# A change to a kernel

A Trainium2 kernel in raw Bass for eight cores. Each change is traced through the code before it is run; then its result is given, and at the end why.

## The inputs

From the reference program:

~~~python
kernel_name = 'mk_vit_tower_d1_tok_img768_r4_cf57db'
~~~

The reference program's inputs, by name, type and shape, before any split over the cores:

~~~text
x: float32 [32, 96, 96, 3]
L0_tok_W: float32 [768, 192]
L0_tok_b: float32 [192]
L0_tok_emb_table: float32 [38, 192]
L0_attn_w_qkv: float32 [576, 192]
L0_attn_w_proj: float32 [192, 192]
L0_attn_b_proj: float32 [192]
L0_ffn_ln1_g: float32 [192]
L0_ffn_ln1_b: float32 [192]
L0_ffn_in_proj_w: float32 [576, 192]
L0_ffn_in_proj_b: float32 [576]
L0_ffn_out_proj_w: float32 [192, 192]
L0_ffn_out_proj_b: float32 [192]
L0_ffn_ln2_g: float32 [192]
L0_ffn_ln2_b: float32 [192]
L0_ffn_router_w: float32 [8, 192]
L0_ffn_router_b: float32 [8]
L0_ffn_w1: float32 [8, 192, 768]
L0_ffn_b1: float32 [8, 768]
L0_ffn_w2: float32 [8, 768, 192]
L0_ffn_b2: float32 [8, 192]
~~~

## The kernel

This version passes the check below. Parts that the changes do not touch are left out, as marked.

~~~python
from contextlib import ExitStack
import numpy as np
import concourse.bass as bass
from concourse import mybir
F32 = mybir.dt.float32
ALU = mybir.AluOpType
ACT = mybir.ActivationFunctionType
AX = mybir.AxisListType
CORES, IMAGES, GRID, PATCH, D = 8, 32, 6, 16, 192
OWN = IMAGES // CORES
OTHERS = IMAGES - OWN
NPATCH = GRID * GRID
TOK = NPATCH + 1
S = TOK + 1
# ... lines 15 to 18 left out
KB = D // 2
OT = 2
PER = OWN // OT
OR = PER * S
XT = 8
XR = OTHERS * NPATCH // XT
# ... lines 25 to 30 stand in the diff
NU = H // HU
NG = NU // 2
R = HU * S
UW = 64
# ... lines 35 to 40 stand in the diff
SHIFT = 13.0 / ALPHA / BETA
STEP = 0.25 * ALPHA * BETA
GROUPS = 4
E, DFF = 8, 768
FC = DFF // 128
EU = E * FC
RING = 12
H_BANKS = 6
# ... lines 49 to 60 stand in the diff
BIG = 3.0e38
CHUNK_TILES = 2
CHUNK_IMAGES = CHUNK_TILES * XR // NPATCH
CHUNKS = [(0, OWN, 0, OT)] + [(OWN + i * CHUNK_IMAGES, CHUNK_IMAGES, OT + i * CHUNK_TILES, CHUNK_TILES)
# ... lines 65 to 69 left out
HALF_ROWS = [slice(0, 64), slice(64, 128)]
# ... lines 71 to 86 left out
C_HEAD = C_W + 1
# ... lines 88 to 92 left out
def build(nc, pat_own, pat_oth, w_tok, pos, b_tok, consts, wqk1, wv1, wproj1, bproj1, wqk2, bq2, bk2, wv2, bv2,
          wproj2, bproj2, affine, affine2, router, b_router, w1, w2, b1, b2, pick, out):
    with ExitStack() as ctx:
        embedding = ExitStack()
        scoring = ExitStack()
        def sb(name, shape, stack=ctx):
            return stack.enter_context(nc.sbuf_tensor(f"{name}_sb", shape, F32))
        def sem(name):
            return ctx.enter_context(nc.semaphore(name))
        def sems(name, n):
            return [sem(f"{name}{i}") for i in range(n)]
# ... lines 104 to 109 left out
        embedding.close()
        X = [sb(f"x_{s}", [128, NP, S]) for s in range(OWN)]
        V = [sb(f"v_{s}", [128, NP, S]) for s in range(OWN)]
# ... lines 113 to 120 stand in the diff
        kt = sb("kt", [128, NG, KEY_IMAGES, HALVES, S], scoring)
        xt = sb("xt", [KB, 2, COLS], scoring)
        ex = sb("ex", [R, UNITS, S], scoring)
        scoring_end = nc.sbuf_base
        scoring.close()
        w2t = sb("w2t", [128, E, FC * D])
        nt = sb("nt", [KB, OT, NG, OR])
# ... lines 128 to 131 left out
        xd = sb("xd", [OR, OT, KC, 2, 64])
        hacc = sb("hacc", [OR, OT, D])
        stat2 = sb("stat2", [OR, OT, 6])
        mv2 = sb("mv2", [OR, OT, 2])
        ve2, veu = sb("ve2", [OR, OT]), sb("veu", [OR, OT])
        rs2, rsu = sb("rs2", [OR, OT]), sb("rsu", [OR, OT])
# ... lines 138 to 146 stand in the diff
        top2 = sb("top2", [OR, OT, 8])
        lrep = sb("lrep", [OR, OT, 2 * E])
        chosen = sb("chosen", [OR, OT, E])
        pe8 = sb("pe8", [OR, OT, E])
        psel = sb("psel", [OR, OT, E])
        psum1 = sb("psum1", [OR, OT])
        pinv1 = sb("pinv1", [OR, OT])
        cmb = sb("cmb", [OR, OT, E])
        yt = sb("yt", [128, KC, OWN_COLS])
        outs = sb("outs", [OR, OT, D])
# ... lines 157 to 165 left out
        wcol = cst[0:R, C_W:C_W + 1]
        sel = [cst[0:R, C_SEL + SUM_ROWS - (b + 1) * HU:C_SEL + 2 * SUM_ROWS - (b + 1) * HU] for b in range(len(BATCHES))]
        head = [cst[:, C_HEAD + h:C_HEAD + h + 1] for h in range(HU)]
        minus_half = cst[:, C_HALF:C_HALF + 1]
# ... lines 170 to 183 stand in the diff
        br = sb("br", [OR, E])
        b1t = sb("b1t", [128, E, FC])
        b2t = sb("b2t", [128, D])
        pickt = sb("pickt", [128, E, 128])
# ... lines 188 to 207 left out
        ps = ctx.enter_context(nc.psum_tensor("ps", [128, 8, 512], F32))
        bank = [ps[:, i, :] for i in range(8)]
# ... lines 210 to 215 left out
        chain_bank = [bank[0:4], bank[4:8]]
# ... lines 217 to 219 left out
        spread_bank = [bank[2], bank[5], bank[6]]
        h_bank, y_bank, out_bank = [bank[i] for i in (0, 1, 3, 4, 2, 5)], bank[7], [bank[4], bank[0]]
# ... lines 222 to 225 left out
        out_done = sem("out_done")
        idle_ready = sem("idle_ready")
        pos_ready, zeroed, zeroed2, cls_done = sems("pos_ready", 2), sem("zeroed"), sem("zeroed2"), sem("cls_done")
        dve_step = sem("dve_step")
        var2_done, veps2_done, rstd2_done = sems("var2_done", OT), sems("veps2_done", OT), sems("rstd2_done", OT)
        vepsu_done, rstdu_done = sems("vepsu_done", OT), sems("rstdu_done", OT)
        var_done, veps_done, rstd_done = sem("var_done"), sem("veps_done"), sem("rstd_done")
        emb_ps, h_done, xn_done, xt_ps, xt_sb = sem("emb_ps"), sem("h_done"), sem("xn_done"), sem("xt_ps"), sem("xt_sb")
        qk_ps, qk_sb = sem("qk_ps"), sem("qk_sb")
        sc_ps, sub_done, exp_done, rz_done, en_done, cs_ps = (sem("sc_ps"), sem("sub_done"), sem("exp_done"), sem("rz_done"),
                                                              sem("en_done"), sem("cs_ps"))
        an_done, at_ps, at_sb, gram_ps, gram_sb = sem("an_done"), sem("at_ps"), sem("at_sb"), sem("gram_ps"), sem("gram_sb")
        v_ps, v_sb, u_ps, u_sb = sem("v_ps"), sem("v_sb"), sem("u_ps"), sem("u_sb")
        diag_done, spread_ps, cinv_done = sem("diag_done"), sem("spread_ps"), sem("cinv_done")
        x_done, half_ps, r_done, vw_done = (sems("x_done", OWN), sems("half_ps", OWN), sems("r_done", OWN),
                                            sems("vw_done", OWN))
        zeroed3 = sem("zeroed3")
        bias_ps, bias_sb = sem("bias_ps"), sem("bias_sb")
        nt_ps, nt_sb, proj_ps = sem("nt_ps"), sem("nt_sb"), sem("proj_ps")
        hown_b, h2_done, u_done, ub_done, xn2_done = sem("hown_b"), sem("h2_done"), sem("u_done"), sem("ub_done"), sem("xn2_done")
        x2_ps, x2_sb, qk2_ps, qk2_sb0, qk2_sb1 = sem("x2_ps"), sem("x2_sb"), sem("qk2_ps"), sem("qk2_sb0"), sem("qk2_sb1")
        v2_ps, v2_sb = sems("v2_ps", OT), sem("v2_sb")
        sc2_ps, sub2_done, exp2_done, an2_done = sem("sc2_ps"), sem("sub2_done"), sem("exp2_done"), sem("an2_done")
        at2_ps, at2_sb, ot_ps, ot_sb, mix_ps = (sem("at2_ps"), sem("at2_sb"), sem("ot_ps"),
                                                          sem("ot_sb"), sem("mix_ps"))
        xp_done, xm_n, xm_ps, xm_sb, router_ps, lsh_done, pe8_done = (sem("xp_done"), sem("xm_n"), sem("xm_ps"), sem("xm_sb"),
                                                                      sem("router_ps"), sem("lsh_done"), sem("pe8_done"))
        cmb_done, cmbt_ps, cmbt_sb, cb_ps, cb_sb0, cb_sb1 = (sem("cmb_done"), sem("cmbt_ps"), sem("cmbt_sb"), sem("cb_ps"),
                                                             sem("cb_sb0"), sem("cb_sb1"))
        h_ps, gelu_done, hc_done, down_done, yt_sb, yo_ps, outs_done = (
# ... lines 256 to 262 stand in the diff
        class Steps:
            def __init__(self, eng, sem_):
                self.eng, self.sem, self.n = eng, sem_, 0
            def done(self, ins):
                self.n += 1
# ... lines 268 to 273 stand in the diff
            return ap.unsqueeze(2).to_broadcast([ap.shape[0], ap.shape[1], n])
        def pairs(b):
            return b[0:HP, 0:NP * S].rearrange("p (a n) -> p a n", n=S)
        def images_of(t):
            return range(t * PER, (t + 1) * PER)
        def unit_view(b, n, w=S):
            return b[0:R, 0:n * w].rearrange("p (a n) -> p a n", n=w)
# ... lines 281 to 287 left out
        LAG = 1
        SEQUENCE = []
        for k in range(2 * ITERS + LAG):
# ... lines 291 to 303 stand in the diff
                    chain(t, k)
        def run_experts(units, down, chain):
# ... lines 306 to 313 stand in the diff
                down(BLOCKS[-1])
        def run(order, steps):
            for step in order:
                steps[step[0]](int(step[1:]))
        @block.sync
        def _(sp):
            for piece in range(PIECES):
                ks = slice(piece * PC // PIECES, (piece + 1) * PC // PIECES)
                sp.dma_start(wtok[:, ks, :], w_tok[:, ks, :]).then_inc(tok_in[piece], 16)
                sp.dma_start(pt_own[:, 0, ks, :], pat_own[:, 0, ks, :]).then_inc(tok_in[piece], 16)
            sp.dma_start(pt_own[:, 1, :, :], pat_own[:, 1, :, :]).then_inc(patches_in[1], 16)
            sp.dma_start(posb[:, 0, :], pos[:, 0, :]).then_inc(pos_in[0], 16)
            sp.dma_start(btok[:, 0, :], b_tok[:, 0, :]).then_inc(pos_in[0], 16)
            for t in range(XT):
                sp.dma_start(pt_oth[:, t, :, :], pat_oth[t]).then_inc(patches_in[OT + t], 16)
                if t == 0:
                    sp.dma_start(cst[:, :], consts).then_inc(consts_in, 16)
                    sp.dma_start(posb[:, 1:3, :], pos[:, 1:3, :]).then_inc(pos_in[1], 16)
                    sp.dma_start(btok[:, 1:3, :], b_tok[:, 1:3, :]).then_inc(pos_in[1], 16)
                if t == 1:
                    for k, (lo, hi) in enumerate([(0, KB), (KB, D)]):
                        sp.dma_start(wqk[0][k][:, :, :], wqk1[lo:hi, :, :]).then_inc(qk1_in, 16)
            for k, (lo, hi) in enumerate([(0, KB), (KB, D)]):
                sp.dma_start(wv[0][k][:, :], wv1[lo:hi, :]).then_inc(attn1_in, 16)
            sp.dma_start(wproj[0][:, :, :], wproj1).then_inc(attn1_in, 16)
            sp.dma_start(bproj[0][:, :], bproj1).then_inc(attn1_in, 16)
            for k, (lo, hi) in enumerate([(0, KB), (KB, D)]):
                sp.dma_start(wqk[1][k][:, :, :], wqk2[lo:hi, :, :]).then_inc(attn2_in, 16)
                sp.dma_start(wv[1][k][:, :], wv2[lo:hi, :]).then_inc(attn2_in, 16)
            for dst, src in ((bq[:, :, :], bq2), (bk[:, :], bk2), (bv[:, :, :], bv2), (wproj[1][:, :, :], wproj2),
                             (bproj[1][:, :], bproj2), (aff[:, :], affine)):
                sp.dma_start(dst, src).then_inc(attn2_in, 16)
            for dst, src in ((aff2[:, :], affine2), (wr[:, :, :], router), (br[:, :], b_router),
                             (b1t[:, :, :], b1), (b2t[:, :], b2), (pickt[:, :, :], pick)):
                sp.dma_start(dst, src).then_inc(moe_in, 16)
            for e in range(E):
                sp.dma_start(w1t[:, e, :, :, :], w1[e]).then_inc(w1_in, 16)
            sp.wait_ge(cs_ps, len(BATCHES))
            for e in range(E):
                if e == 0:
                    for s in range(OWN):
                        sp.wait_ge(x_done[s], ITERS + 1)
                elif e % 2 == 0:
                    sp.wait_ge((h2_done, x2_ps, sc2_ps)[e // 2 - 1], OT)
# ... lines 358 to 365 stand in the diff
            mm = nc.tensor.matmul
            def tr(dst, src, n):
                return nc.tensor.transpose(dst, src, ident[0:n, 0:n])
            def keep_busy(free_bank, n):
                for _ in range(n):
                    mm(free_bank[:, 0:128], idle[:, 0:128], idle[:, 0:128], start=True, stop=True)
# ... lines 372 to 376 left out
            def embed(i):
# ... lines 378 to 382 left out
                for k in range(PC):
                    if i == 0 and k % (PC // PIECES) == 0:
                        pe.wait_ge(tok_in[k // (PC // PIECES)], 32)
                    src = pt_own[:, i, k, :] if i < OT else pt_oth[:, i - OT, k, :]
# ... lines 387 to 397 left out
            def qk(chunk):
# ... lines 399 to 404 left out
                for g in range(NG):
                    if chunk >= 1:
                        pe.wait_ge(qk_sb, (chunk - 1) * QK_PIECES + (g + 1) * GROUP_PIECES)
                    for kind in range(2):
                        dst = qk_bank[g][:, kind * width:(kind + 1) * width]
# ... lines 410 to 441 left out
            def own_v(half):
# ... lines 443 to 445 left out
                for i in range(PER):
                    s = half * PER + i
                    dst = qk_bank[half][0:S, i * D:(i + 1) * D]
                    tok = slice(s * S, (s + 1) * S)
# ... lines 450 to 452 left out
            def own_gram(s):
# ... lines 454 to 461 left out
                for h in range(H):
                    p, rows = h // 2, slice(h % 2 * 64, h % 2 * 64 + S)
                    last = mm(emb_bank[s % 2][rows, p * S:(p + 1) * S], at[:, s, h, :], at[:, s, h, :], start=True, stop=True)
                last.then_inc(gram_ps, 1)
            def own_u(i):
# ... lines 467 to 469 left out
                for h in range(H):
                    p, rows = h // 2, slice(h % 2 * 64, h % 2 * 64 + S)
# ... lines 472 to 484 left out
            def half_step(s, k):
                n = k // 2
                if k % 2 == 0:
                    pe.wait_ge(x_done[s], n + 1)
                    left, right = X[s], X[s]
                else:
                    pe.wait_ge(vw_done[s], 2 * (n + 1))
                    left, right = V[s], W[s]
                for h in range(H):
                    p, half, rows = h // 2, HALF_ROWS[h % 2], slice(h % 2 * 64, h % 2 * 64 + S)
# ... lines 495 to 509 stand in the diff
                C = chain_bank[t]
                tok = slice(t * OR, (t + 1) * OR)
                images = range(t * PER, (t + 1) * PER)
# ... lines 513 to 520 stand in the diff
                    for s in images:
                        pe.wait_ge(x_done[s], ITERS + 1)
                    for s in images:
                        for p in range(NP):
                            g, j = p // 3, p % 3
                            c = g * OR + s % PER * S
                            last = mm(C[0][j * 32:(j + 1) * 32, c:c + S], ubd[0:64 + S, s, p, :], X[s][0:64 + S, p, :], start=True, stop=True)
                    last.then_inc(nt_ps, 1)
                if k == 1:
                    pe.wait_ge(nt_sb, t + 1)
                    project(nt, 0, t, C[1][0:OR, 0:D]).then_inc(proj_ps, 1)
                if k == 3:
                    pe.wait_ge(xn2_done, t + 1)
                    features(t, C[0]).then_inc(x2_ps, 1)
                if k == 4:
# ... lines 536 to 538 left out
                    for g in range(NG):
                        if t == g == 0:
                            pe.wait_ge(bias_sb, 1)
                        for kind in range(2):
                            dst = C[2 + g][:, kind * OR:(kind + 1) * OR]
# ... lines 544 to 546 left out
                if k == 5:
                    for g, ready in enumerate((qk2_sb0, qk2_sb1)):
                        pe.wait_ge(ready, (HALVES + HU) * (t + 1))
# ... lines 550 to 559 left out
                if k == 6:
                    for s in images:
                        pe.wait_ge(an2_done, s + 1)
                        for i in range(NU):
                            last = tr(at2_bank(t, s)[0:TOK, i * R:(i + 1) * R], an[:, s, i, 0:TOK], R)
                        last.then_inc(at2_ps, 1)
# ... lines 566 to 582 stand in the diff
                    for c in range(KC):
                        last = tr(C[1][:, c * OR:(c + 1) * OR], xd[:, t, c, :, :].rearrange("p i n -> p (i n)"), OR)
                    last.then_inc(xm_ps, 1)
                if k == 10:
                    pe.wait_ge(xm_sb, KC * (t + 1))
# ... lines 588 to 603 stand in the diff
                for j in range(units.start, units.stop, 2):
                    e, f = j // FC, j % FC
                    if j == 0:
                        pe.wait_ge(w1_in, 16 * E)
                    if j == FIRST_BLOCK + 4:
                        pe.wait_ge(cb_sb0, 1)
                        pe.wait_ge(cb_sb1, 1)
                    elif j >= 4:
# ... lines 612 to 618 stand in the diff
            def down(units):
# ... lines 620 to 633 stand in the diff
            def inverse(t, k):
                for s in images_of(t):
                    half_step(s, k)
                if t == 0 and k < 2:
                    own_u(2 + k)
            def busy_chain(t, k):
                keep_busy(bank[3], FILL.get((t, k), 0))
                chain(t, k)
            run_sequence(inverse, busy_chain)
            run_experts(hidden, down, busy_chain)
            for t in range(OT):
                pe.wait_ge(yt_sb, t + 1)
                tok = slice(t * OR, (t + 1) * OR)
                for c in range(KC):
                    last = mm(out_bank[t][0:OR, c * 64:(c + 1) * 64], yt[:, c, tok], stack, start=True, stop=True)
                last.then_inc(yo_ps, 1)
        @block.scalar
        def _(act):
            def copy(dst, src, scale=1.0):
                return nc.scalar.activation(dst, src, ACT.Copy, scale=scale)
            def turned(i):
                act.wait_ge(xt_ps, i + 1)
                m = TILE_ROWS[i]
                copy(xt[:, :, cols(i)], tr_bank[0:KB, 0:256].rearrange("p (k n) -> p k n", k=2)[:, :, 0:m]).then_inc(xt_sb, 1)
            def qk(chunk):
# ... lines 659 to 666 left out
                for g in range(NG):
                    act.wait_ge(qk_ps, chunk * NG + g + 1)
                    keys, queries = [qk_bank[g][:, i * width:(i + 1) * width].rearrange("p (b n) -> p b n", b=n) for i in range(2)]
                    for half, rows in enumerate(HALF_ROWS):
                        place = key_image(first)
                        copy(kt[rows, g, place:place + n, half, toks[0]:toks[1]], keys[rows]).then_inc(qk_sb, 1)
                    for h in range(HU):
                        copy(qm[:, g, first:first + n, h, toks[0]:toks[1]], queries, head[h]).then_inc(qk_sb, 1)
# ... lines 675 to 686 left out
            def inverse(t, k):
# ... lines 688 to 698 left out
            def chain(t, k):
                C = chain_bank[t]
                tok = slice(t * OR, (t + 1) * OR)
                images = slice(t * PER, (t + 1) * PER)
                if k == 0:
                    act.wait_ge(nt_ps, t + 1)
                    copy(nt[:, t, :, :], C[0][0:KB, 0:NG * OR].rearrange("p (g n) -> p g n", g=NG)).then_inc(nt_sb, 1)
# ... lines 706 to 711 left out
                if k == 4:
# ... lines 713 to 719 left out
                    for h in range(HU):
                        nc.scalar.activation(qm2[:, 0, images, h, :], queries, ACT.Identity, bias=bq[:, 0, h:h + 1], scale=head[h])\
                            .then_inc(qk2_sb0, 1)
                if k == 5:
                    act.wait_ge(sub2_done, t + 1)
# ... lines 725 to 750 stand in the diff
                        spread_copy(copy, i).then_inc(cb_sb0, 1)
            def gelu(units):
                for j in units:
                    e, f = j // FC, j % FC
# ... lines 755 to 774 stand in the diff
            st = Steps(dve, dve_step)
            def front(i):
                m = TILE_ROWS[i]
# ... lines 778 to 784 left out
                VE.tensor_tensor(h, emb_bank[i % 2][0:m, 0:D], posb[0:m, pattern, :], ALU.add).then_inc(h_done, 1)
# ... lines 786 to 789 left out
            def back(i):
# ... lines 791 to 795 left out
                VE.tensor_scalar(xn[0:m, p, :], h, mv[0:m, p, 0:1], rstd[0:m, p:p + 1], ALU.subtract, ALU.mult).then_inc(xn_done, 1)
            def shift(b):
                n, u0 = BATCH_UNITS[b], UNIT0[b]
                src = unit_view(sc_bank[b % 2], n)
# ... lines 800 to 827 left out
            def own_u(i):
# ... lines 829 to 832 left out
                for h in range(2):
                    rows = slice(h * 64, h * 64 + S)
# ... lines 835 to 858 left out
            def inverse(t, k):
# ... lines 860 to 882 left out
            def chain(t, k):
                C = chain_bank[t]
                tok = slice(t * OR, (t + 1) * OR)
                images = slice(t * PER, (t + 1) * PER)
# ... lines 887 to 897 left out
                if k == 4:
# ... lines 899 to 903 left out
                    for half, rows in enumerate(HALF_ROWS):
                        VE.tensor_scalar(kt2[rows, 1, images, half, :], keys[rows], bk[rows, 1:2], None, ALU.add).then_inc(qk2_sb1, 1)
# ... lines 906 to 908 left out
                if k == 5:
                    dve.wait_ge(sc2_ps, t + 1)
                    src = pair_bank[t][0:R, :, 0:GROUPS * S].rearrange("p b (u n) -> p b u n", n=S)[:, :, :, 0:TOK]
# ... lines 912 to 914 left out
                    VE.tensor_tensor(ex2[:, t, :, :].rearrange("p (b u) n -> p b u n", b=2), src,
                                    most.unsqueeze(3).to_broadcast([R, 2, GROUPS, TOK]), ALU.subtract).then_inc(sub2_done, 1)
                if k == 6:
# ... lines 918 to 920 left out
                    st.done(VE.reciprocal(rz2[:, t, :], zs2[:, t, :]))
                    st.wait()
                    exps = ex2[:, t, :, :].rearrange("p (g s k) n -> p s g k n", g=NG, k=HALVES)
                    scale = rz2[:, t, :].rearrange("p (g s k) -> p s g k", g=NG, k=HALVES)
                    for i in range(PER):
# ... lines 926 to 939 stand in the diff
                    VE.tensor_tensor(xp[:, t, :], ub[:, t, :], C[0][0:OR, 0:D], ALU.add).then_inc(xp_done, 1)
                    moments(t, xp[:, t, :], xp_done, t + 1)
                if k == 9:
                    once = xp[:, t, :].rearrange("p (c n) -> p c n", c=KC)
                    normalize(t, xd[:, t, :, :, :], once.unsqueeze(2).to_broadcast([OR, KC, 2, 64]), rs2, rstd2_done[t], 2, xm_n)
# ... lines 945 to 970 stand in the diff
            def weigh(units):
                if units.start == 0:
                    dve.wait_ge(cb_sb0, 2)
                    dve.wait_ge(cb_sb1, 1)
                for j in units:
                    dve.wait_ge(gelu_done, j + 1)
                    VE.tensor_tensor(ht[:, j % RING, :], ht[:, j % RING, :], cb[:, j // FC, :], ALU.mult).then_inc(hc_done, 1)
# ... lines 978 to 981 left out
            for t in range(OT):
                dve.wait_ge(hacc_done, t + 1)
                dve.wait_ge(yo_ps, t + 1)
                VE.tensor_tensor(outs[:, t, :], hacc[:, t, :], out_bank[t][0:OR, 0:D], ALU.add).then_inc(outs_done, 1)
        @block.gpsimd
        def _(pool):
            G = nc.gpsimd
            def inv_sqrt(dst, ve, var, nth, var_done, veps_done, rstd_done, factor=None, eps=EPS):
                pool.wait_ge(var_done, nth)
                if factor:
                    G.tensor_scalar(ve, var, factor, eps, ALU.mult, ALU.add).then_inc(veps_done, 1)
                else:
                    G.tensor_scalar(ve, var, eps, None, ALU.add).then_inc(veps_done, 1)
                pool.wait_ge(veps_done, nth)
                G.tensor_tensor(dst, ve, minus_half[0:dst.shape[0], :], ALU.pow).then_inc(rstd_done, 1)
            def tile(i):
                m, p = TILE_ROWS[i], i % 2
                inv_sqrt(rstd[0:m, p:p + 1], veps[0:m, p:p + 1], mv[0:m, p, 1:2], i + 1, var_done, veps_done, rstd_done)
# ... lines 1000 to 1012 left out
            G.memset(ubd[:, :, :, :], 0.0).then_inc(zeroed3, 1)
            G.memset(cmbt[:, :], 0.0).then_inc(cmbt_zero, 1)
            pool.wait_ge(pos_in[0], 32)
            G.tensor_tensor(posb[:, 0, :], posb[:, 0, :], btok[:, 0, :], ALU.add).then_inc(pos_ready[0], 1)
# ... lines 1017 to 1020 left out
            G.tensor_tensor(posb[:, 1:3, :], posb[:, 1:3, :], btok[:, 1:3, :], ALU.add).then_inc(pos_ready[1], 1)
            run(POOL_ORDER, {"R": tile, "C": class_token, "N": softmax})
            pool.wait_ge(attn1_in, ATTN1_IN)
            for t in range(OT):
                pool.wait_ge(xn_done, t + 1)
                G.tensor_tensor(hown[:, t, :], hown[:, t, :], bproj[0][:, :], ALU.add).then_inc(hown_b, 1)
            def inverse(t, k):
# ... lines 1028 to 1032 left out
            def chain(t, k):
                if k == 1:
                    inv_sqrt(rs2[:, t:t + 1], ve2[:, t:t + 1], mv2[:, t, 1:2], 1, var2_done[t], veps2_done[t], rstd2_done[t],
                             1 + EPS, EPS * EPS)
                    inv_sqrt(rsu[:, t:t + 1], veu[:, t:t + 1], mv2[:, t, 1:2], 1, var2_done[t], vepsu_done[t], rstdu_done[t])
# ... lines 1038 to 1043 stand in the diff
                if k == 8:
                    pool.wait_ge(xp_done, t + 1)
                    G.tensor_tensor(hacc[:, t, :], h2[:, t, :], xp[:, t, :], ALU.add).then_inc(hacc_done, 1)
            run_sequence(inverse, chain)
def core_images(c):
    return [(c * OWN + i) % IMAGES for i in range(IMAGES)]
def kernel(**inputs):
    import concourse.bacc as bacc
    from concourse.bass_utils import run_bass_kernel_spmd
    a = {k: np.asarray(v) for k, v in inputs.items()}
    f = np.float32
    x = a["x"].reshape(IMAGES, GRID, PATCH, GRID, PATCH, 3).transpose(0, 1, 3, 2, 4, 5).reshape(IMAGES, NPATCH, PD)
# ... lines 1056 to 1071 left out
    for half in range(2):
        consts[half * 64:half * 64 + S, C_SHIFT:C_SHIFT + S] = SHIFT * np.eye(S, dtype=f)
    for h in range(HU):
        rows = slice(h * S, (h + 1) * S)
# ... lines 1076 to 1078 left out
        for half in range(2):
# ... lines 1080 to 1082 left out
    UF = HU * DH
    def qk_columns(w):
        o = np.zeros((w.shape[1], 2 * NG, 128), f)
        for g in range(NG):
            for kind in range(2):
                for half in range(2):
                    r0 = (1 - kind) * D + (2 * g + half) * UF
                    o[:, 2 * g + kind, half * 64:half * 64 + UF] = w[r0:r0 + UF].T
        return o
    def qk_layout(w):
        return qk_columns(w)
    def v_dense(w):
# ... lines 1095 to 1108 stand in the diff
    bq2 = np.zeros((128, NG, HU), f)
    for g in range(NG):
        for h in range(HU):
# ... lines 1112 to 1120 stand in the diff
        for k in range(2):
            affine[:, 2 * k + n] = v1[k * KB:(k + 1) * KB]
        for c in range(KC):
            affine2[:, 2 * c + n] = np.tile(v2[c * 64:(c + 1) * 64], 2)
    b2 = np.zeros((128, D), f)
    b2[0:E] = a["L0_ffn_b2"]
    w1 = a["L0_ffn_w1"].reshape(E, KC, 64, FC // 2, 2, 128).transpose(0, 4, 2, 3, 1, 5).reshape(E, 128, FC // 2, KC, 128)
    shared = {
# ... lines 1129 to 1137 stand in the diff
    }
    shared = {k: np.ascontiguousarray(v) for k, v in shared.items()}
    in_maps = []
    for c in range(CORES):
        imgs = core_images(c)
        own = np.zeros((OWN, S, PD), f)
# ... lines 1144 to 1155 left out
~~~

## The check

Each version is built for the chip and then run in the instruction-level simulator with its race detector on. The run must end, and the outputs must be finite and agree with the reference within bounds. A version can fail by a data race, a semaphore race, a deadlock, NaN or inf, wrong values, a read of memory that it has not written, or a refusal by the build. The simulator fills memory that was never written with NaN and refuses most reads of bytes that still belong to an earlier tile.

## Change 1, to the kernel above

~~~diff
--- before.py
+++ after.py
@@ -25,6 +25,8 @@
 TILES = OT + XT
 TILE_ROWS = [OR] * OT + [XR] * XT
 OWN_COLS = OWN * S
+TR = PER * TOK
+MC = OWN * TOK
 COLS = OWN_COLS + OTHERS * NPATCH
 H, DH = 12, 16
 HU = 3
@@ -35,6 +37,7 @@
 UNITS = IMAGES * NU
 ITERS = 6
 NP = H // 2
+HG = H // 4
 HP = 128
 ALPHA = float(min(np.roots([1.0, 7.0, 15.0, 13.0]).real))
 BETA = 7.0 + ALPHA
@@ -49,12 +52,13 @@
 FIRST_BLOCK = 8
 BLOCKS = [range(0, FIRST_BLOCK)] + [range(j, min(j + H_BANKS, EU)) for j in range(FIRST_BLOCK, EU, H_BANKS)]
 KC = D // 64
+OUT_ROWS = [slice(0, 32), slice(32, TOK)]
 def hidden_bank(j):
     return j % 4 if j < FIRST_BLOCK else (j - FIRST_BLOCK) % H_BANKS
 SPREAD = 3
 WARM_UP = 7
-FILL = {(0, 3): 11, (0, 9): 8, (0, 11): 8}
-LATE = [(1, 11), (1, 12)]
+FILL = {(0, 3): 11, (0, 9): 8}
+LATE = [(0, 11), (1, 11), (1, 12)]
 EPS = 1e-5
 SCALE = DH ** -0.5
 ROOT = float(np.float32(np.sqrt(PADS)))
@@ -113,8 +117,8 @@
         W = [sb(f"w_{s}", [128, NP, S]) for s in range(OWN)]
         gall = [sb(f"gall_{s}", [128, NP, S]) for s in range(OWN)]
         at = sb("at", [S, OWN, H, S])
-        ht = sb("ht", [128, RING, OWN_COLS])
-        cb = sb("cb", [128, E, OWN_COLS])
+        ht = sb("ht", [128, RING, MC])
+        cb = sb("cb", [128, E, MC])
         if nc.sbuf_base < embedding_end:
             sb("embedding_rest", [128, (embedding_end - nc.sbuf_base) // 4])
         qm = sb("qm", [128, NG, IMAGES, HU, S], scoring)
@@ -138,9 +142,9 @@
         xn2 = sb("xn2", [OR, OT, D])
         x2 = [sb("x2a", [KB, OWN_COLS]), sb("x2b", [KB, OWN_COLS])]
         qm2 = sb("qm2", [128, NG, OWN, HU, S])
-        v2 = sb("v2", [S, OWN, NU * UW])
-        ot = sb("ot", [128, OT, NG, OR])
-        xm = sb("xm", [128, KC, OWN_COLS])
+        v2 = sb("v2", [S, OWN, D + DH])
+        ot = sb("ot", [128, OT, HG, OR])
+        xm = sb("xm", [128, KC, MC])
         lg = sb("lg", [OR, OT, 2 * E])
         lsh = sb("lsh", [OR, OT, E])
         top8 = sb("top8", [OR, OT, 8])
@@ -170,14 +174,14 @@
         stack = cst[:, C_STACK:C_STACK + 64]
         ones = cst[:, C_ONE:C_ONE + 128]
         w1t = sb("w1t", [128, E, FC // 2, KC, 128])
-        cmbt = sb("cmbt", [128, OWN_COLS])
+        cmbt = sb("cmbt", [128, MC])
         wqk = [[sb(f"wqk{l}{k}", [KB, 2 * NG, 128]) for k in range(2)] for l in range(2)]
-        wv = [[sb(f"wv{l}{k}", [KB, (D, NU * UW)[l]]) for k in range(2)] for l in range(2)]
-        wproj = [sb(f"wproj{l}", [(KB, 128)[l], NG, D]) for l in range(2)]
+        wv = [[sb(f"wv{l}{k}", [KB, D]) for k in range(2)] for l in range(2)]
+        wproj = [sb(f"wproj{l}", [(KB, 128)[l], (NG, HG)[l], D]) for l in range(2)]
         bproj = [sb(f"bproj{l}", [OR, D]) for l in range(2)]
         bq = sb("bq", [128, NG, HU])
         bk = sb("bk", [128, NG])
-        bv = sb("bv", [128, NG, OR])
+        bv = sb("bv", [128, HG, OR])
         aff = sb("aff", [KB, 4])
         aff2 = sb("aff2", [128, 2 * KC])
         wr = sb("wr", [64, KC, E])
@@ -256,7 +260,7 @@
             sem("h_ps"), sem("gelu_done"), sem("hc_done"), sem("down_done"), sem("yt_sb"), sem("yo_ps"),
             sem("outs_done"))
         hacc_done = sem("hacc_done")
-        cmbt_zero, warm_done = sem("cmbt_zero"), sem("warm_done")
+        cmbt_zero, warm_done, v2_end = sem("cmbt_zero"), sem("warm_done"), sem("v2_end")
         block = ctx.enter_context(nc.Block())
         GROUP_PIECES = HALVES + HU
         QK_PIECES = NG * GROUP_PIECES
@@ -268,6 +272,10 @@
                 ins.then_inc(self.sem, 1)
             def wait(self):
                 self.eng.wait_ge(self.sem, self.n)
+        def tokens(ap):
+            return ap.rearrange("p (s n) -> p s n", n=S)[:, :, 0:TOK]
+        def token_cols(t):
+            return slice(t * TR, (t + 1) * TR)
         def cols(i):
             return slice(i * OR, (i + 1) * OR) if i < OT else slice(OWN_COLS + (i - OT) * XR, OWN_COLS + (i - OT + 1) * XR)
         def wide(ap, n):
@@ -291,13 +299,12 @@
             SEQUENCE += [("I", t, k - t * LAG) for t in range(OT) if 0 <= k - t * LAG < 2 * ITERS]
         for k in range(11):
             SEQUENCE += [("C", 0, k), ("C", 1, k)]
-        SEQUENCE += [("C", 0, 11)]
         def spread_copy(copy, i):
             n = min(SPREAD, E - i * SPREAD)
             return copy(cb[:, i * SPREAD:i * SPREAD + n, :],
-                        spread_bank[i][:, 0:n * OWN_COLS].rearrange("p (e n) -> p e n", e=n))
-        def run_sequence(inverse, chain, last=len(SEQUENCE)):
-            for kind, t, k in SEQUENCE[0:last]:
+                        spread_bank[i][:, 0:n * MC].rearrange("p (e n) -> p e n", e=n))
+        def run_sequence(inverse, chain):
+            for kind, t, k in SEQUENCE:
                 if kind == "I":
                     inverse(t, k)
                 else:
@@ -306,8 +313,8 @@
             for n, block_units in enumerate(BLOCKS):
                 units(block_units)
                 if n == 0:
-                    chain(1, 11)
-                    chain(1, 12)
+                    for t, k in LATE:
+                        chain(t, k)
                 elif down:
                     down(BLOCKS[n - 1])
             if down:
@@ -358,8 +365,9 @@
                 sp.dma_start(w2t[:, e, :], w2[e]).then_inc(w2_in, 16)
             for t in range(OT):
                 sp.wait_ge(outs_done, t + 1)
-                sp.dma_start(out[t * PER, :, :], outs[0:TOK, t, :]).then_inc(out_done, 16)
-            sp.wait_ge(out_done, 16 * OWN)
+                for rows in OUT_ROWS:
+                    sp.dma_start(out[t * PER, rows, :], outs[rows, t, :]).then_inc(out_done, 16)
+            sp.wait_ge(out_done, 16 * OWN * len(OUT_ROWS))
         QK1_IN, ATTN1_IN, ATTN2_IN, MOE_IN = 16 * 2, 16 * 4, 16 * 10, 16 * 6
         @block.tensor
         def _(pe):
@@ -495,15 +503,16 @@
                     last = mm(inv_bank[s][rows, p * S:(p + 1) * S], left[half, p, :], right[half, p, :], start=True, stop=True)
                 last.then_inc(half_ps[s], 1)
             def project(src, l, t, dst):
-                for g in range(NG):
-                    last = mm(dst, src[:, t, g, :], wproj[l][:, g, :], start=(g == 0), stop=(g == NG - 1))
+                n = (NG, HG)[l]
+                for g in range(n):
+                    last = mm(dst, src[:, t, g, :], wproj[l][:, g, :], start=(g == 0), stop=(g == n - 1))
                 return last
             def features(t, dst):
                 tr(dst[0:KB, 0:OR], xn2[:, t, 0:KB], OR)
                 return tr(dst[0:KB, OR:2 * OR], xn2[:, t, KB:D], OR)
             def values2(t, i):
                 tok = slice((t * PER + i) * S, (t * PER + i + 1) * S)
-                dst = chain_bank[t][1][0:S, i * 256:(i + 1) * 256]
+                dst = chain_bank[t][1][0:S, i * D:(i + 1) * D]
                 mm(dst, x2[0][:, tok], wv[1][0][:, :], start=True, stop=False)
                 mm(dst, x2[1][:, tok], wv[1][1][:, :], start=False, stop=True).then_inc(v2_ps[t], 1)
             def chain(t, k):
@@ -513,8 +522,8 @@
                 if k == 0 and t == 0:
                     pe.wait_ge(u_sb, 2 * OWN)
                     pe.wait_ge(attn2_in, ATTN2_IN)
-                    for g in range(NG):
-                        last = mm(bank[2][0:OR, 0:D], bv[:, g, :], wproj[1][:, g, :], start=(g == 0), stop=(g == NG - 1))
+                    for g in range(HG):
+                        last = mm(bank[2][0:OR, 0:D], bv[:, g, :], wproj[1][:, g, :], start=(g == 0), stop=(g == HG - 1))
                     last.then_inc(bias_ps, 1)
                 if k == 0:
                     pe.wait_ge(u_sb, 2 * OWN)
@@ -566,17 +575,16 @@
                 if k == 7:
                     pe.wait_ge(v2_sb, t + 1)
                     pe.wait_ge(at2_sb, PER * (t + 1))
-                    for g in range(NG):
-                        for s in images:
-                            for half in range(2):
-                                i = 2 * g + half
-                                c = (g * PER + s % PER) * R
-                                last = mm(C[2][half * 64:half * 64 + 64, c:c + R],
-                                          v2[0:TOK, s, i * UW:(i + 1) * UW],
-                                          at[0:TOK, s, i * HU:(i + 1) * HU, :].rearrange("p h n -> p (h n)"), start=True, stop=True)
+                    if t == 0:
+                        pe.wait_ge(v2_end, 1)
+                    for s in images:
+                        for h in range(H):
+                            c = h // 4 * OR + s % PER * S
+                            last = mm(C[2][h % 4 * 32:(h % 4 + 1) * 32, c:c + S], v2[0:TOK, s, h * DH:h * DH + 32], at[0:TOK, s, h, :],
+                                      start=True, stop=True)
                     last.then_inc(ot_ps, 1)
                 if k == 8:
-                    pe.wait_ge(ot_sb, HU * (t + 1))
+                    pe.wait_ge(ot_sb, t + 1)
                     project(ot, 1, t, C[0][0:OR, 0:D]).then_inc(mix_ps, 1)
                 if k == 9:
                     pe.wait_ge(xm_n, t + 1)
@@ -588,16 +596,16 @@
                     if t == 0:
                         pe.wait_ge(moe_in, MOE_IN)
                     for c in range(KC):
-                        last = mm(C[2][0:OR, 0:E], xm[0:64, c, tok], wr[:, c, :], start=(c == 0), stop=(c == KC - 1))
+                        last = mm(C[2][0:TR, 0:E], xm[0:64, c, token_cols(t)], wr[:, c, :], start=(c == 0), stop=(c == KC - 1))
                     last.then_inc(router_ps, 1)
                 if k == 11:
                     pe.wait_ge(cmb_done, t + 1)
-                    tr(C[2][0:E, 0:OR], cmb[:, t, :], OR).then_inc(cmbt_ps, 1)
+                    tr(C[2][0:E, 0:TR], cmb[0:TR, t, :], TR).then_inc(cmbt_ps, 1)
                 if k == 12:
                     pe.wait_ge(cmbt_sb, OT)
                     for e in range(E):
-                        i = e % SPREAD * OWN_COLS
-                        last = mm(spread_bank[e // SPREAD][:, i:i + OWN_COLS], pickt[:, e, :], cmbt[:, :], start=True, stop=True)
+                        i = e % SPREAD * MC
+                        last = mm(spread_bank[e // SPREAD][:, i:i + MC], pickt[:, e, :], cmbt[:, :], start=True, stop=True)
                         if e % SPREAD == SPREAD - 1 or e == E - 1:
                             last.then_inc(cb_ps, 1)
             def hidden(units):
@@ -612,7 +620,7 @@
                         pe.wait_ge(gelu_done, j + 2 - (4 if j < FIRST_BLOCK + 4 else H_BANKS))
                     for c in range(KC):
                         for i, rows in enumerate(HALF_ROWS):
-                            last = mm(h_bank[hidden_bank(j + i)][:, 0:OWN_COLS], w1t[rows, e, f // 2, c, :], xm[rows, c, :],
+                            last = mm(h_bank[hidden_bank(j + i)][:, 0:MC], w1t[rows, e, f // 2, c, :], xm[rows, c, :],
                                       start=(c == 0), stop=(c == KC - 1))
                             if c == KC - 1:
                                 last.then_inc(h_ps, 1)
@@ -620,14 +628,14 @@
                 if units.start == 0:
                     pe.wait_ge(w2_in, 16 * E)
                     for c in range(KC):
-                        mm(y_bank[0:64, c * OWN_COLS:(c + 1) * OWN_COLS], b2t[:, c * 64:(c + 1) * 64], cmbt[:, :],
+                        mm(y_bank[0:64, c * MC:(c + 1) * MC], b2t[:, c * 64:(c + 1) * 64], cmbt[:, :],
                            start=(c == 0), stop=False)
                 for j in range(units.start, units.stop, 2):
                     pe.wait_ge(hc_done, j + 2)
                     for c in range(KC):
                         for i, rows in enumerate(HALF_ROWS):
                             e, f = (j + i) // FC, (j + i) % FC
-                            last = mm(y_bank[rows, c * OWN_COLS:(c + 1) * OWN_COLS], w2t[:, e, f * D + c * 64:f * D + (c + 1) * 64],
+                            last = mm(y_bank[rows, c * MC:(c + 1) * MC], w2t[:, e, f * D + c * 64:f * D + (c + 1) * 64],
                                       ht[:, (j + i) % RING, :], start=(j == 0 and i == 1 and c == 0), stop=(j + 2 == EU and c == KC - 1))
                             if c == KC - 1:
                                 last.then_inc(down_done, 1)
@@ -725,26 +733,30 @@
                     nc.scalar.activation(ex2[:, t, :, :], ex2[:, t, :, :], ACT.Exp, scale=SCALE).then_inc(exp2_done, 1)
                 if k == 6:
                     act.wait_ge(v2_ps[t], PER)
-                    copy(v2[:, images, :], C[1][0:S, :].rearrange("p (s n) -> p s n", s=PER)).then_inc(v2_sb, 1)
+                    copy(v2[:, images, 0:D], C[1][0:S, 0:PER * D].rearrange("p (s n) -> p s n", s=PER)).then_inc(v2_sb, 1)
                     for i in range(PER):
                         act.wait_ge(at2_ps, PER * t + i + 1)
                         copy(at[0:TOK, t * PER + i, :, :], at2_bank(t, i)[0:TOK, 0:H * S].rearrange("p (h n) -> p h n", n=S))\
                             .then_inc(at2_sb, 1)
+                if k == 7:
+                    act.wait_ge(ot_ps, t + 1)
+                    copy(ot[:, t, :, :], C[2][:, 0:HG * OR].rearrange("p (g n) -> p g n", g=HG)).then_inc(ot_sb, 1)
                 if k == 9:
                     act.wait_ge(xm_ps, t + 1)
                     if t == 0:
                         act.wait_ge(moe_in, MOE_IN)
                     for c in range(KC):
-                        nc.scalar.activation(xm[:, c, tok], C[1][:, c * OR:(c + 1) * OR], ACT.Identity,
+                        nc.scalar.activation(xm[:, c, token_cols(t)].rearrange("p (s n) -> p s n", n=TOK),
+                                             tokens(C[1][:, c * OR:(c + 1) * OR]), ACT.Identity,
                                              bias=aff2[:, 2 * c + 1:2 * c + 2], scale=aff2[:, 2 * c:2 * c + 1]).then_inc(xm_sb, 1)
                 if k == 10:
                     act.wait_ge(lsh_done, t + 1)
-                    nc.scalar.activation(pe8[:, t, :], lsh[:, t, :], ACT.Exp).then_inc(pe8_done, 1)
+                    nc.scalar.activation(pe8[0:TR, t, :], lsh[0:TR, t, :], ACT.Exp).then_inc(pe8_done, 1)
                 if k == 11:
                     act.wait_ge(cmbt_ps, t + 1)
                     if t == 0:
                         act.wait_ge(cmbt_zero, 1)
-                    copy(cmbt[0:E, tok], C[2][0:E, 0:OR]).then_inc(cmbt_sb, 1)
+                    copy(cmbt[0:E, token_cols(t)], C[2][0:E, 0:TR]).then_inc(cmbt_sb, 1)
                 if k == 12:
                     for i in range(0, -(-E // SPREAD), 2):
                         act.wait_ge(cb_ps, i + 1)
@@ -755,20 +767,22 @@
                     act.wait_ge(h_ps, j + 1)
                     if j >= RING:
                         act.wait_ge(down_done, j - RING + 1)
-                    nc.scalar.activation(ht[:, j % RING, :], h_bank[hidden_bank(j)][:, 0:OWN_COLS], ACT.Gelu, bias=b1t[:, e, f:f + 1])\
+                    nc.scalar.activation(ht[:, j % RING, :], h_bank[hidden_bank(j)][:, 0:MC], ACT.Gelu, bias=b1t[:, e, f:f + 1])\
                         .then_inc(gelu_done, 1)
-            run_sequence(inverse, chain, len(SEQUENCE) - 1)
+            run_sequence(inverse, chain)
             nc.scalar.activation(warm[:, :], idle[0:1, 0:1], ACT.Gelu).then_inc(warm_done, 1)
             act.wait_ge(warm_done, 1)
-            chain(0, 11)
             run_experts(gelu, None, chain)
             act.wait_ge(down_done, EU)
             for t in range(OT):
                 tok = slice(t * OR, (t + 1) * OR)
-                copy(yt[:, :, tok], y_bank[:, 0:KC * OWN_COLS].rearrange("p (c n) -> p c n", c=KC)[:, :, tok]).then_inc(yt_sb, 1)
+                copy(yt[:, :, tok].rearrange("p c (s n) -> p c s n", n=S)[:, :, :, 0:TOK],
+                     y_bank[:, 0:KC * MC].rearrange("p (c s n) -> p c s n", c=KC, n=TOK)[:, :, images_of(t).start:images_of(t).stop, :])\
+                    .then_inc(yt_sb, 1)
             for t in range(OT):
                 act.wait_ge(outs_done, t + 1)
-                nc.scalar.dma_start(out[t * PER + 1, :, :], outs[S:S + TOK, t, :]).then_inc(out_done, 16)
+                for rows in OUT_ROWS:
+                    nc.scalar.dma_start(out[t * PER + 1, rows, :], outs[S + rows.start:S + rows.stop, t, :]).then_inc(out_done, 16)
         @block.vector
         def _(dve):
             VE = nc.vector
@@ -926,14 +940,6 @@
                         dst = an[:, t * PER + i, :, 0:TOK].rearrange("p (g k) n -> p g k n", g=NG)
                         VE.tensor_tensor(dst, exps[:, i], scale[:, i].unsqueeze(3).to_broadcast([R, NG, HALVES, TOK]), ALU.mult)\
                             .then_inc(an2_done, 1)
-                if k == 7:
-                    dve.wait_ge(ot_ps, t + 1)
-                    src = C[2][:, 0:NG * PER * R].rearrange("p (s h n) -> p s h n", h=HU, n=S)
-                    dst = ot[:, t, :, :].rearrange("p g (s n) -> p (g s) n", n=S)
-                    VE.tensor_scalar(dst, src[:, :, 0, :], head[0], None, ALU.mult).then_inc(ot_sb, 1)
-                    for h in range(1, HU):
-                        dve.wait_ge(ot_sb, HU * t + h)
-                        VE.scalar_tensor_tensor(dst, src[:, :, h, :], head[h], dst, ALU.mult, ALU.add).then_inc(ot_sb, 1)
                 if k == 8:
                     dve.wait_ge(ub_done, t + 1)
                     dve.wait_ge(mix_ps, t + 1)
@@ -945,26 +951,26 @@
                 if k == 10:
                     dve.wait_ge(moe_in, MOE_IN)
                     dve.wait_ge(router_ps, t + 1)
-                    st.done(VE.tensor_tensor(lg[:, t, 0:E], C[2][0:OR, 0:E], br[:, :], ALU.add))
+                    st.done(VE.tensor_tensor(lg[0:TR, t, 0:E], C[2][0:TR, 0:E], br[0:TR, :], ALU.add))
                     st.wait()
-                    st.done(VE.max(top8[:, t, :], lg[:, t, 0:E]))
+                    st.done(VE.max(top8[0:TR, t, :], lg[0:TR, t, 0:E]))
                     st.wait()
-                    VE.tensor_scalar(lsh[:, t, :], lg[:, t, 0:E], top8[:, t, 0:1], None, ALU.subtract).then_inc(lsh_done, 1)
-                    st.done(VE.tensor_copy(top2[:, t, 0:2], top8[:, t, 0:2]))
+                    VE.tensor_scalar(lsh[0:TR, t, :], lg[0:TR, t, 0:E], top8[0:TR, t, 0:1], None, ALU.subtract).then_inc(lsh_done, 1)
+                    st.done(VE.tensor_copy(top2[0:TR, t, 0:2], top8[0:TR, t, 0:2]))
                     st.wait()
-                    st.done(VE.match_replace(lrep[:, t, :], top2[:, t, :], lg[:, t, :], BIG))
+                    st.done(VE.match_replace(lrep[0:TR, t, :], top2[0:TR, t, :], lg[0:TR, t, :], BIG))
                     st.wait()
-                    st.done(VE.tensor_tensor(chosen[:, t, :], lrep[:, t, 0:E], lg[:, t, 0:E], ALU.not_equal))
+                    st.done(VE.tensor_tensor(chosen[0:TR, t, :], lrep[0:TR, t, 0:E], lg[0:TR, t, 0:E], ALU.not_equal))
                 if k == 11:
                     dve.wait_ge(pe8_done, t + 1)
                     st.wait()
-                    st.done(VE.tensor_tensor(psel[:, t, :], pe8[:, t, :], chosen[:, t, :], ALU.mult))
+                    st.done(VE.tensor_tensor(psel[0:TR, t, :], pe8[0:TR, t, :], chosen[0:TR, t, :], ALU.mult))
                     st.wait()
-                    st.done(VE.tensor_reduce(psum1[:, t:t + 1], psel[:, t, :], axis=AX.X, op=ALU.add))
+                    st.done(VE.tensor_reduce(psum1[0:TR, t:t + 1], psel[0:TR, t, :], axis=AX.X, op=ALU.add))
                     st.wait()
-                    st.done(VE.reciprocal(pinv1[:, t:t + 1], psum1[:, t:t + 1]))
+                    st.done(VE.reciprocal(pinv1[0:TR, t:t + 1], psum1[0:TR, t:t + 1]))
                     st.wait()
-                    VE.tensor_scalar(cmb[:, t, :], psel[:, t, :], pinv1[:, t:t + 1], None, ALU.mult).then_inc(cmb_done, 1)
+                    VE.tensor_scalar(cmb[0:TR, t, :], psel[0:TR, t, :], pinv1[0:TR, t:t + 1], None, ALU.mult).then_inc(cmb_done, 1)
                 if k == 12:
                     dve.wait_ge(cb_ps, 2)
                     spread_copy(VE.tensor_copy, 1).then_inc(cb_sb1, 1)
@@ -1038,6 +1044,8 @@
                 if k == 8:
                     inv_sqrt(rs2[:, t:t + 1], ve2[:, t:t + 1], mv2[:, t, 1:2], 2, var2_done[t], veps2_done[t], rstd2_done[t])
                 if k == 2:
+                    if t == 0:
+                        G.memset(v2[:, :, D:D + DH], 0.0).then_inc(v2_end, 1)
                     pool.wait_ge(bias_sb, 1)
                     pool.wait_ge(u_done, t + 1)
                     G.tensor_tensor(ub[:, t, :], u[:, t, :], bproj[1][:, :], ALU.add).then_inc(ub_done, 1)
@@ -1095,14 +1103,10 @@
         return w[2 * D:].T
     def proj_dense(w):
         return w.T.reshape(NG, KB, D).transpose(1, 0, 2)
-    def v_layout(w):
-        o = np.zeros((w.shape[1], NU, UW), f)
-        o[:, :, 0:UF] = w[2 * D:].T.reshape(w.shape[1], NU, UF)
-        return o.reshape(w.shape[1], NU * UW)
-    def proj_layout(w):
-        o = np.zeros((2, 64, NG, D), f)
-        o[:, 0:UF] = w.T.reshape(NG, 2, UF, D).transpose(1, 2, 0, 3)
-        return o.reshape(128, NG, D)
+    def by_head(rows):
+        o = np.zeros((4, 32, HG, rows.shape[1]), f)
+        o[:, 0:DH] = rows.reshape(HG, 4, DH, rows.shape[1]).transpose(1, 2, 0, 3)
+        return o.reshape(128, HG, rows.shape[1])
     wq, wi, bi = a["L0_attn_w_qkv"], a["L0_ffn_in_proj_w"], a["L0_ffn_in_proj_b"]
     b2d = qk_layout(bi.reshape(3 * D, 1))[0]
     bk2 = np.stack([b2d[2 * g] for g in range(NG)], axis=1)
@@ -1112,9 +1116,6 @@
             for half in range(2):
                 rows = slice(half * 64 + h * DH, half * 64 + (h + 1) * DH)
                 bq2[rows, g, h] = b2d[2 * g + 1][rows]
-    bv2 = np.zeros((2, 64, NG), f)
-    bv2[:, 0:UF] = bi[2 * D:].reshape(NG, 2, UF).transpose(1, 2, 0)
-    bv2 = bv2.reshape(128, NG)
     affine, affine2 = np.zeros((KB, 4), f), np.zeros((128, 2 * KC), f)
     for n, name in enumerate(("g", "b")):
         v1, v2 = a["L0_ffn_ln1_" + name], a["L0_ffn_ln2_" + name]
@@ -1129,9 +1130,9 @@
         "w_tok": a["L0_tok_W"].reshape(PC, 128, D).transpose(1, 0, 2), "pos": pos, "b_tok": b_tok, "consts": consts,
         "wqk1": qk_layout(wq), "wv1": v_dense(wq), "wproj1": proj_dense(a["L0_attn_w_proj"]),
         "bproj1": np.tile(a["L0_attn_b_proj"], (OR, 1)),
-        "wqk2": qk_layout(wi), "bq2": bq2, "bk2": bk2, "wv2": v_layout(wi),
-        "bv2": np.repeat(bv2[:, :, None], OR, axis=2),
-        "wproj2": proj_layout(a["L0_ffn_out_proj_w"]), "bproj2": np.tile(a["L0_ffn_out_proj_b"], (OR, 1)), "affine": affine,
+        "wqk2": qk_layout(wi), "bq2": bq2, "bk2": bk2, "wv2": v_dense(wi),
+        "bv2": by_head(np.tile(bi[2 * D:, None], (1, OR))),
+        "wproj2": by_head(a["L0_ffn_out_proj_w"].T), "bproj2": np.tile(a["L0_ffn_out_proj_b"], (OR, 1)), "affine": affine,
         "affine2": affine2, "router": a["L0_ffn_router_w"].T.reshape(KC, 64, E).transpose(1, 0, 2), "b_router": np.tile(a["L0_ffn_router_b"], (OR, 1)),
         "w1": w1, "w2": a["L0_ffn_w2"].reshape(E, FC, 128, D).transpose(0, 2, 1, 3).reshape(E, 128, FC * D),
         "b1": a["L0_ffn_b1"].reshape(E, FC, 128).transpose(2, 0, 1), "b2": b2, "pick": pick,
~~~

### Trace

1. Hunks in order:
 - Sizes: TR = 2*37 = 74, MC = 4*37 = 148, HG = 3, against OR = 76 and OWN_COLS = 152. OUT_ROWS is added. FILL loses (0, 11) and LATE gains it.
 - Buffers: `ht`, `cb`, `xm` and `cmbt` narrow to MC. `v2` becomes [S, OWN, 208], `ot` and `bv` take HG, and `wv`/`wproj` change shape.
 - Semaphore `v2_end`; helpers `tokens` and `token_cols`; the sequence loses ("C", 0, 11).
 - Output DMAs are split in two, with a new `out_done` total.
 - PE: `project`, `values2`, bias, k = 7, 8, 10, 11, 12, `hidden`, `down`.
 - ACT: k = 6, 7, 9, 10, 11, gelu, the `yt` copy, output DMAs.
 - DVE: k = 7 removed; k = 10 and 11 on TR rows.
 - Pool: memset of the `v2` tail. Host: `by_head`, `v_dense`.

2. Host layout. `rows.reshape(HG, 4, DH, n)` sends row g*64+j*16+d to head 4g+j, placed at partition 32j+d, group g. On PE, head h goes to partitions h%4*32, column h//4*76 + s%2*38. For h = 0, partition 0 and column 0; h = 5, partition 32 and column 76; h = 11, partition 96 and column 152. These agree. Partitions 32j+16 to 32j+31 hold the next head's values under this head's attention. They meet the zero rows of `wproj` and are finite. Closed.

3. Does head 11 read past written `v2`? It reads 176:208. ACT writes 0:192, and Pool writes 192:208 with `G.memset(v2[:, :, D:D + DH], 0.0).then_inc(v2_end, 1)`. PE waits `v2_end` at t == 0, k == 7, before both halves. The memset overlays the old scoring space, but Pool has passed `chain(0, 1)`, which waits `var2_done[0]`. That comes from DVE after `proj_ps`, and so after all scoring matmuls on PE. Ordered.

4. Is k = 7 legal? K = 37, M = 32, output starts at partitions 0, 32, 64 and 96. The Trainium skill's TensorE page allows those column tiles, and all matmuls start at row 0, so no two row tiles meet in bank 2 or 6. Every matmul is a group of its own. The four heads per group fill 128 partitions and three groups fill 228 columns, exactly what ACT copies.

5. The removed DVE block took `wait_ge(ot_ps, t + 1)` with it. DVE's next wait is `mix_ps`, which follows PE's `wait_ge(ot_sb, t + 1)`, which follows ACT's read. `ot_sb` now rises by one per half, and PE waits 1 and 2. The order holds.

6. `values2`: columns 0:192 and 192:384 of one bank. The first group is complete when the second clears bits, and the copy takes 0:384. Fine.

7. Moved (0, 11). PE runs `hidden(range(0, 8))` first, in banks 0, 1, 3, 4. At j = 4 it waits `gelu_done` 2, at j = 6 it waits 4, and ACT runs `gelu` for that block before its late chain. Then (0, 11) transposes into bank 2 and (1, 11) into bank 6, outside the hidden banks. The fill into bank 3, which would have hit unread hidden data, is gone for (0, 11).

8. Does DVE still run (0, 11)? Its driver lines are left out. `weigh` waits `cb_sb1`, so DVE must run its late steps before it. LATE existed before the change, while the printed `run_experts` spelled those steps out by hand, so a left-out line used LATE. That use would include (0, 11). The deciding lines are not printed, and nothing shown makes a deadlock.

9. Router side. `xm` halves fill 0:74 and 74:148, and the router takes 74 rows. All DVE k = 10 and 11 operands stop at TR. The transpose uses `ident` of 74, and `cmbt` gets 0:74 and 74:148 after Pool's zeroing. Spread uses 3*148 = 444 columns and `y_bank` 3*148 = 444, both within 512. No row from 74 up is read.

10. Output DMAs: rows 0:32 and 32:37, then 38:70 and 70:75. Eight DMAs give 128 = 16*4*2. Correct.

11. `yt` stays [128, KC, OWN_COLS]. The write is now `copy(yt[:, :, tok].rearrange("p c (s n) -> p c s n", n=S)[:, :, :, 0:TOK], ...)`. For t = 0 it fills columns 0:37 and 38:75; for t = 1, 76:113 and 114:151. Columns 37, 75, 113 and 151 of each c are not written. Before the change the copy filled all 76 columns per half.

12. Who reads them? PE still runs `mm(out_bank[t][0:OR, c * 64:(c + 1) * 64], yt[:, c, tok], stack, ...)`, with `tok = slice(t * OR, (t + 1) * OR)`, so 76 stationary columns, 37 and 75 among them. Does another line fill them? No other printed line writes `yt` and the diff adds no memset of it. A left-out one would have had no purpose while the copy was complete, though it cannot be excluded.

13. What lies there? `yt` is allocated after `scoring.close()`, over old scoring space. `w2t` takes 36,864 bytes and the printed tensors up to `yt` add tens of KiB, so it likely falls past `qm` and `kt`, on `xt` with 96 partitions or `ex` with 114. On such bytes the upper partitions were never written, and the rest belongs to an earlier tensor. K = 128 reads them all.

14. Does it reach the result? A stationary column makes only its own output row, so rows 37 and 75 are spoilt, in PSUM and then in `outs[:, t, :]`. The output DMAs skip both rows, so the exported values would be right. The read itself is still of bytes that nothing wrote under that name.

15. Ranking. The `yt` pad read occurs on every schedule, at the last matmuls. The layouts, banks and semaphores traced above close. The expected first failure is this read of unwritten bytes, possibly seen as NaN on the way. What could save the version is an unseen initialisation of `yt`, or stale finite bytes that the simulator accepts.

Verdict before the run: it reads memory that it has not written, or goes out of bounds (chance of passing: 27 in 100).

### Result

The version read memory that it had not written, or went out of bounds.

~~~text
RuntimeError: Attempt to read data for sbuf tensor yt_sb (id: 67) accessed memory that's potentially conflicting with
  - ex_sb (line 103, 
~~~

## Trying a fix

Steps 11 and 12 found it: `yt_sb` (id 67) is `yt`, whose pad columns PE reads unwritten. The bytes still belong to `ex_sb`, a placement step 13 allowed; 103 is a source line, and the message is cut there. The pads need finite writes before `yt_sb` releases PE.

~~~diff
--- before.py
+++ after.py
@@ -651,5 +651,5 @@
             run_experts(hidden, down, busy_chain)
             for t in range(OT):
-                pe.wait_ge(yt_sb, t + 1)
+                pe.wait_ge(yt_sb, 2 * (t + 1))
                 tok = slice(t * OR, (t + 1) * OR)
                 for c in range(KC):
@@ -777,7 +777,8 @@
             for t in range(OT):
                 tok = slice(t * OR, (t + 1) * OR)
-                copy(yt[:, :, tok].rearrange("p c (s n) -> p c s n", n=S)[:, :, :, 0:TOK],
-                     y_bank[:, 0:KC * MC].rearrange("p (c s n) -> p c s n", c=KC, n=TOK)[:, :, images_of(t).start:images_of(t).stop, :])\
-                    .then_inc(yt_sb, 1)
+                dst = yt[:, :, tok].rearrange("p c (s n) -> p c s n", n=S)
+                src = y_bank[:, 0:KC * MC].rearrange("p (c s n) -> p c s n", c=KC, n=TOK)[:, :, images_of(t).start:images_of(t).stop, :]
+                copy(dst[:, :, :, 0:TOK], src).then_inc(yt_sb, 1)
+                copy(dst[:, :, :, TOK:S], src[:, :, :, 0:S - TOK]).then_inc(yt_sb, 1)
             for t in range(OT):
                 act.wait_ge(outs_done, t + 1)
~~~

ACT now fills columns 37, 75, 113 and 151 of each `c` with a finite written token of `y_bank`, after all `down` work. Two increments per half match PE's waits for 2 and 4. The pads reach only output rows 37 and 75, which no DMA exports. No space is added. The remaining risk is a second fault at the tail or a left-out wait on `yt_sb`; neither appears likely. Chance of passing: 90 in 100.

The patched version passed the check.

The run confirms that the written pads let the version pass; the patched version was not run on a chip. The patch cures the fault and keeps the compact layout. PE now waits for one more ACT copy per half before its last matmuls. The two edits ran together, so neither is proven alone. A zero fill of the pads by another engine, ordered after the last use of `ex` and with its own semaphore, would be another way to mend it.

## Why change 1 failed

The rule is that bytes must be written under a tensor's own name before most reads, this matmul's included, whatever becomes of the result; it comes from the check's text and the message. The original kernel kept the same PE line safe with a copy of all 76 columns per half. Only discarded rows depend on the pads, so a chip's outputs should be unharmed (not run); only the checker objects.

The trace in hindsight. The forecast was right, and by the true cause: steps 11 and 12 decided it, with the four pad columns and the 76-column read.

Step 5 is false in "DVE's next wait is `mix_ps`": at k = 8 `dve.wait_ge(ub_done, t + 1)` comes first, then `mix_ps`. The ordering it argued still holds. Step 2 is too general in saying that partitions 32j+16 to 32j+31 hold the next head's values: for head 11 there is no next head, and they hold products of the zeroed tail of `v2` that step 3 describes. Its conclusion stands.

Step 13 left the placement open between `xt` and `ex`; the run settled it as `ex`. Its doubt, and step 12's about an unseen initialisation, are settled: nothing protected this read. Step 3 leaned on left-out DVE lines for `var2_done`, and step 8 on left-out driver lines. The trace named no second fault, and the patched version showed none.

To carry over. When a copy into a padded buffer is narrowed to the valid columns, check whether every later reader was narrowed too or the pads are still written some other way, above all where the buffer reuses the space of a closed tensor; a discarded output row does not excuse the read in this check.
